# A change to a kernel

A Trainium2 kernel in raw Bass. Each change is traced through the code before it is run; then its result is given, and at the end why.

## The inputs

From the reference program:

~~~python
kernel_name = 'mk_sandwich_d1_jaxref_r8_1c7572'
~~~

The reference program's inputs, by name, type and shape:

~~~text
L0_attn_hidden_states: float32 [2, 1024, 128]
L0_attn_W_basis: float32 [64, 128]
L0_attn_W_v: float32 [128, 128]
L0_attn_b_v: float32 [128]
L0_attn_W_o: float32 [128, 128]
L0_attn_b_o: float32 [128]
L0_ffn_gate_w: float32 [64, 128]
L0_ffn_gate_bias: float32 [64]
L0_ffn_Wg: float32 [64, 88, 128]
L0_ffn_Wu: float32 [64, 88, 128]
L0_ffn_Wd: float32 [64, 128, 88]
L0_ffn_Sg: float32 [176, 128]
L0_ffn_Su: float32 [176, 128]
L0_ffn_Sd: float32 [128, 176]
~~~

## The kernel

This version passes the check below. Parts that the changes do not touch are left out, as marked.

~~~python
from contextlib import ExitStack
import numpy as np
import concourse.bass as bass
from concourse import mybir
F32 = mybir.dt.float32
F32R = mybir.dt.float32r
ACT = mybir.ActivationFunctionType
ALU = mybir.AluOpType
AX = mybir.AxisListType
P = 128
EXPERTS = 64
GROUPS = 8
TOP_GROUPS = 4
ROUTED_SCALE = 2.5
EPS = 1e-5
MASKED = -1e30
TAKEN = -3e38
NO_SCORE = 3e38
PACK = 8
PER_CHUNK = P // PACK
def build(nc, x, w_basis_t, w_v, b_v, w_o_t, b_o, gate_w_t, gate_bias, w_experts, w_shared_up,
          w_shared_down, out):
    batches, seq, C = x.shape
    R = w_basis_t.shape[1]
    TILES = batches * seq // P
    QUADS = TILES // 4
    QPB = seq // 512
    TPB = seq // P
    ROUNDS, SETS = w_experts.shape[0], w_experts.shape[1]
    SHARED, _, TWO_S = w_shared_up.shape
    SROWS = TWO_S // 2
    SCALE = 1.0 / float(R) ** 0.5
    E = EXPERTS
    GE = E // GROUPS
    assert C == P and QPB == 2 and SETS * PER_CHUNK == E and QUADS == 4
    x_tiles = x.rearrange("b (t p) c -> p (b t) c", p=P)
    out_tiles = out.rearrange("b (t p) c -> p (b t) c", p=P)
    with ExitStack() as ctx:
        def sb(name, shape, dt=F32):
            return ctx.enter_context(nc.sbuf_tensor(name, shape, dt))
        def sem(name):
            return ctx.enter_context(nc.semaphore(name))
        ps = ctx.enter_context(nc.psum_tensor("ps", [P, 8, 512], F32))
# ... lines 44 to 66 left out
        xn_t = sb("xn_t", [P, 2, 512])
        lat_hi = sb("lat_hi", [P, TILES * P], F32R)
        lat_lo = sb("lat_lo", [P, TILES * P], F32R)
        lat_hl = sb("lat_hl", [P, TILES * P], F32R)
        neg_max_t = sb("neg_max_t", [P, 2, 512], F32R)
        wvo_sb = sb("wvo_sb", [P, C])
        vals = sb("vals", [P, TILES, C + 4])
        neg_max = sb("neg_max", [P, TILES])
        arena = sb("arena", [P, 2 * TPB * 512])
        exp_t = arena[:, :].rearrange("p (k j n) -> p k j n", k=2, j=TPB)
        hid, gated, up_w = (arena[:, n:n + 1024].rearrange("p (k n) -> p k n", k=2)
                            for n in (0, 1024, 2048))
        half = TPB * 512
        y_t = arena[:, half:half + 512 * QUADS].rearrange("p (q n) -> p q n", n=512)
        row_sum_inv = sb("row_sum_inv", [P, TILES])
        att = sb("att", [P, 2, 4, C])
        xn2 = sb("xn2", [P, 4, C])
        x2_t = sb("x2_t", [P, 512])
        x_hi = sb("x_hi", [P, TILES * P], F32R)
        x_lo = sb("x_lo", [P, TILES * P], F32R)
        scores = sb("scores", [P, 2, 4, E])
        choice = sb("choice", [P, 2, 4, E])
        big = [sb(f"big{n}", [P, 4 * GROUPS, 4 >> n]) for n in range(3)]
        small = [sb(f"small{n}", [P, 4 * GROUPS, 4 >> n]) for n in range(3)]
        low_big = sb("low_big", [P, 4 * GROUPS, 2])
        group_score = sb("group_score", [P, 4, GROUPS])
        group_top = sb("group_top", [P, 4, 8])
        group_find = sb("group_find", [P, 4, 8])
        group_left = sb("group_left", [P, 4, GROUPS])
        group_in = sb("group_in", [P, 4, GROUPS])
        masked = sb("masked", [P, 4, E])
        top8 = sb("top8", [P, 4, 8])
        left = sb("left", [P, 4, E])
        route = sb("route", [P, 4, E])
        route_x = sb("route_x", [P, 4, E, PACK])
        wsum = sb("wsum", [P, 4])
        winv = sb("winv", [P, 4])
        route_w = sb("route_w", [P, SETS, TILES * P])
        sh_raw = sb("sh_raw", [P, SHARED, 3 * P])
        sh_hi = sb("sh_hi", [P, SHARED, 3 * P], F32R)
        sh_lo = sb("sh_lo", [P, SHARED, 3 * P], F32R)
        w_raw = sb("w_raw", [P, SETS, 3 * P])
        w_hi = sb("w_hi", [P, SETS, 3 * P], F32R)
        w_lo = sb("w_lo", [P, SETS, 3 * P], F32R)
        hid_hi = lat_hl[:, 0:1024].rearrange("p (k n) -> p k n", k=2)
        hid_lo = lat_hi[:, 0:1024].rearrange("p (k n) -> p k n", k=2)
        s_x = [sem(f"x_loaded{q}") for q in range(QUADS)]
        s_w = sem("small_weights_loaded")
        s_const = sem("constants_made")
        s_pool = sem("pool_step")
        s_dve = sem("dve_step")
        s_act = sem("act_step")
        s_var = sem("variance_ready")
        s_rstd = sem("rstd_ready")
        s_xn = sem("xn_ready")
        s_xn_tp = sem("xn_transposed_psum")
        s_xn_t = sem("xn_t_ready")
        s_lat = sem("latent_psum")
        s_lhi = sem("lat_hi_ready")
        s_llo = sem("lat_lo_ready")
        s_wvop = sem("wvo_psum")
        s_wvo = sem("wvo_ready")
        s_vp = sem("vals_psum")
        s_v = sem("vals_ready")
        s_rows = sem("score_rows_psum")
        s_max = sem("row_max_ready")
        s_mrow = sem("max_row_psum")
        s_mhi = sem("neg_max_hi_ready")
        s_mlo = sem("neg_max_t_ready")
        s_cols = sem("score_cols_psum")
        s_exp = sem("exp_ready")
        s_pv = sem("att_psum")
        s_att = sem("att_ready")
        s_xn2 = sem("xn2_ready")
        s_x2p = sem("x2_t_psum")
        s_x2 = sem("x2_t_ready")
        s_xhi = sem("x_hi_ready")
        s_xlo = sem("x_lo_ready")
        s_lg = sem("logits_psum")
        s_sc = sem("scores_ready")
        s_choice = sem("choice_ready")
        s_gin = sem("groups_chosen")
        s_masked = sem("masked_ready")
        s_route = sem("route_ready")
        s_rx = sem("route_x_ready")
# ... lines 152 to 157 left out
        s_whi = sem("w_hi_ready")
# ... lines 159 to 164 left out
        s_hid = sem("hidden_ready")
        s_hhi = sem("hidden_hi_ready")
        s_hlo = sem("hidden_lo_ready")
        s_down = sem("down_done")
        s_yt = sem("y_t_ready")
        s_yp = sem("y_psum")
        s_y = sem("y_ready")
        s_out = sem("out_stored")
        W_LOADS = 8
        def stage(name):
            if name[0] in "ABCGK":
                return name[0], int(name[1]), int(name[2])
            return name[0], int(name[1:]), 0
        ORDER = [stage(name) for name in (
            "S0 P0 S1 S2 Q0 P1 A00 A01 A02 Q1 A03 V0 A10 M0 P2 B00 S3 B01 A11 Q2 B02 B03 V1 A12 "
            "C00 A13 C01 M1 A20 P3 V2 B10 D0 Q3 B11 L0 V3 A21 B12 B13 A22 B14 B15 A23 B16 B17 X0 "
            "M2 C10 A30 C11 D1 B20 Y0 B21 A31 X1 A32 B22 B23 C20 L1 E0 A33 F0 C21 Y1 M3 H0 R0 R1 "
            "B30 B31 J0 B32 E1 B33 D2 B34 I0 B35 B36 B37 O0 K00 F1 X2 C30 H1 Z0 J1 C31 Y2 K01 D3 "
            "W0 G00 I1 G01 Z1 Z2 O1 R2 W1 R3 E2 F2 X3 W2 Z3 Y3 K10 Z4 K11 H2 W3 E3 F3 J2 Z5 I2 O2 "
            "W4 G10 G11 K20 H3 K21 J3 W5 G20 Z6 G21 I3 W6 Z7 O3 W7 Z8 Z9 W8 K30 Z10 W9 Z11 W10 "
            "Z12 W11 Z13 K31 W12 G30 Z14 W13 Z15 W14 G31 Z16 W15 Z17 W16 Z18 W17 Z19 W18 Z20 W19 "
            "Z21 W20 Z22 W21 R4 Z23 W22 R5 "
        ).split()]
        def keys_of(q):
            return 4 * (q % QPB) + 4
        def cols_before(q):
            return sum(keys_of(k) for k in range(q))
        def stage_before(at, kinds):
            found = [st for st in ORDER[:at] if st[0] in kinds]
            return found[-1] if found else None
        NORMS = [st[:2] for st in ORDER if st[0] in "SDX"]
        def buffer_of(what, q):
            return q % 2 + (0 if what == "S" else 2)
        FIRST = []
        for quads in ((0,), (1, 2), (3,)):
            FIRST += [(q, c, False) for q in quads for c in range(SHARED)]
            FIRST += [(q, c, True) for q in quads for c in range(SETS)]
        FIRST_STEPS = len(FIRST)
        SHARED_STEPS = QUADS * SHARED
        def weighted(s):
            if not isinstance(s, int) or s >= FIRST_STEPS:
                return s - (SHARED_STEPS - 1)
            return sum(routed for _, _, routed in FIRST[:s + 1])
        def is_routed(s):
            return not isinstance(s, int) or s >= FIRST_STEPS or FIRST[s][2]
        STEPS0 = SHARED_STEPS
        PER_ROUND = 4 * SETS
        ALL_STEPS = STEPS0 + ROUNDS * PER_ROUND
        LAG = 2
        AHEAD = 2
        WD = 2 * P
        def gate_bank(k):
            return 4 if k % 2 == 0 else 2
        Y_OUT = 4 + LAG
        Y_TURN = Y_OUT + 1
        Y_STATS = Y_OUT + 2
        Y_NORM = Y_OUT + 3
        def quads_at(k, stage):
            return [q for q in range(QUADS) if k == 4 * q + stage]
        LAST_S = ALL_STEPS - PER_ROUND
        TAIL = range(4 * QUADS + Y_NORM)
        def acc_bank(q):
            return (6, 7, 0, 1)[q]
        def last_user(c):
            return max(s for s in range(FIRST_STEPS) if FIRST[s][1:] == (c, True))
        def free_at(r, c):
            return (r - 1) * PER_ROUND + (STEPS0 + 4 * c + 6)
        def norm_on_pool(what, q):
            return (what == "P" and q >= 2) or (what == "Y" and q < 2)
        def later(s, n):
            return not isinstance(s, int) or s >= n
        block = ctx.enter_context(nc.Block())
        @block.sync
        def _(sp):
            sp.dma_start(x_sb[:, 0:4, :], x_tiles[:, 0:4, :]).then_inc(s_x[0], 16)
            for half in range(2):
                sp.dma_start(wb_sb[:, R * half:R * half + R], w_basis_t).then_inc(s_w, 16)
            sp.dma_start(wv_sb[:], w_v).then_inc(s_w, 16)
            sp.dma_start(wo_sb[:], w_o_t).then_inc(s_w, 16)
            sp.dma_start(bv_sb[:], b_v).then_inc(s_w, 16)
            sp.dma_start(bo_sb[:], b_o.to_broadcast([P, C])).then_inc(s_w, 16)
            sp.dma_start(gw_sb[:], gate_w_t).then_inc(s_w, 16)
            sp.dma_start(gb_sb[:], gate_bias.to_broadcast([P, E])).then_inc(s_w, 16)
            for q in range(1, QUADS):
                sp.dma_start(x_sb[:, 4 * q:4 * q + 4, :],
                             x_tiles[:, 4 * q:4 * q + 4, :]).then_inc(s_x[q], 16)
            for c in range(SHARED):
                sp.dma_start(sh_raw[:, c, 0:2 * SROWS], w_shared_up[c]).then_inc(s_shl, 16)
                sp.dma_start(sh_raw[0:SROWS, c, WD:WD + P], w_shared_down[c]).then_inc(s_shl, 16)
            for c in range(SETS):
                sp.dma_start(w_raw[:, c, :], w_experts[0, c]).then_inc(s_wl[c], 16)
            with sp.Fori(0, ROUNDS - 1) as r:
                for c in range(SETS):
                    sp.wait_ge(s_whi, r * SETS + (c + 1))
                    sp.wait_ge(s_wlo, r * SETS + (c + 1))
                    sp.dma_start(w_raw[:, c, :], w_experts[r + 1, c]).then_inc(s_wl[c], 16)
            for q in range(QUADS):
                sp.wait_ge(s_y, q + 1)
                sp.dma_start(out_tiles[:, 4 * q:4 * q + 4, :],
                             x_sb[:, 4 * q:4 * q + 4, :]).then_inc(s_out, 16)
            sp.wait_ge(s_out, 16 * QUADS)
        @block.gpsimd
        def _(pool):
            g = nc.gpsimd
            steps = [0]
            def link(ins):
                steps[0] += 1
                ins.then_inc(s_pool, 1)
                pool.wait_ge(s_pool, steps[0])
# ... lines 274 to 290 left out
            def low_part(q):
                pool.wait_ge(s_x2, q + 1)
                pool.wait_ge(s_xhi, q + 1)
                own = slice(512 * q, 512 * q + 512)
                g.tensor_tensor(x_lo[:, own], x2_t[:, :], x_hi[:, own],
                                ALU.subtract).then_inc(s_xlo, 1)
            def inv_sqrt(n, k):
                if n:
                    pool.wait_ge(s_rstd, n)
                pool.wait_ge(s_var, n + 1)
                link(g.tensor_scalar(var_e[:], mv[:, k, :, 1], EPS, None, ALU.add))
                g.tensor_tensor(rstd[:, k], var_e[:], minus_half[:], ALU.pow).then_inc(s_rstd, 1)
            def hidden(k, s):
                pool.wait_ge(s_gated, s + 1)
                pool.wait_ge(s_upw, weighted(s))
                if not is_routed(s - 1):
                    pool.wait_ge(s_hid, s)
                pool.wait_ge(s_hlo, s - 1)
                g.tensor_tensor(hid[:, k, :], gated[:, k, :], up_w[:, k, :],
                                ALU.mult).then_inc(s_hid, 1)
            def scale(n, k, src, dst):
                pool.wait_ge(s_rstd, n + 1)
                for t in range(4):
                    ins = g.tensor_scalar(dst(t), src(t), mv[:, k, t, 0:1], rstd[:, k, t:t + 1],
                                          ALU.subtract, ALU.mult)
                return ins
            def add_bias(q):
                pool.wait_ge(s_sc, q + 1)
                pool.wait_ge(s_w, 16 * W_LOADS)
                if q >= 2:
                    pool.wait_ge(s_gin, q - 1)
                    pool.wait_ge(s_masked, q - 1)
                g.tensor_tensor(choice[:, q % 2], scores[:, q % 2],
                                gb_sb[:, :].unsqueeze(1).to_broadcast([P, 4, E]),
                                ALU.add).then_inc(s_choice, 1)
            def mask_groups(q):
                pool.wait_ge(s_gin, q + 1)
                if q:
                    pool.wait_ge(s_route, q)
                g.tensor_tensor(masked[:].rearrange("p t (g k) -> p t g k", k=GE),
                                choice[:, q % 2].rearrange("p t (g k) -> p t g k", k=GE),
                                group_in[:, :, :].unsqueeze(3).to_broadcast([P, 4, GROUPS, GE]),
                                ALU.mult).then_inc(s_masked, 1)
            for what, q, _ in ORDER:
                if what in "SDX":
                    inv_sqrt(NORMS.index((what, q)), buffer_of(what, q))
                elif what == "P" and norm_on_pool(what, q):
                    pool.wait_ge(s_xn_tp, q - 1)
                    pool.wait_ge(s_xn, q)
                    scale(NORMS.index(("S", q)), q % 2, lambda t: x_sb[:, 4 * q + t, :],
                          lambda t: xn[:, q % 2, t, :]).then_inc(s_xn, 1)
                elif what == "Y" and norm_on_pool(what, q):
                    if q >= 1:
                        pool.wait_ge(s_x2p, q)
# ... lines 345 to 350 left out
                elif what == "L":
# ... lines 352 to 354 left out
                    g.tensor_tensor(sh_lo[0:SROWS, q, WD:WD + P],
                                    sh_raw[0:SROWS, q, WD:WD + P],
                                    sh_hi[0:SROWS, q, WD:WD + P],
                                    ALU.subtract).then_inc(s_shlo, 1)
                elif what == "R" and q < SETS:
                    pool.wait_ge(s_whi, q + 1)
                    g.tensor_tensor(w_lo[:, q, :], w_raw[:, q, :], w_hi[:, q, :],
                                    ALU.subtract).then_inc(s_wlo, 1)
                elif what == "E":
                    low_part(q)
                elif what == "Z" and q == 0:
                    pool.wait_ge(s_pv, 2 * (QUADS - 1))
                    g.memset(hid, 0.0).then_inc(s_hid0, 1)
                elif what == "Z" and is_routed(q):
                    hidden(q % 2, q)
            with pool.Fori(1, ROUNDS - 1) as r:
                for k in range(PER_ROUND):
                    hidden(k % 2, r * PER_ROUND + (STEPS0 + k))
            for k in TAIL:
                if k < PER_ROUND:
                    hidden(k % 2, LAST_S + k)
                for q in quads_at(k, Y_STATS):
                    inv_sqrt(len(NORMS) + q, 2 + q % 2)
        @block.scalar
        def _(act):
            a = nc.scalar
            def keep_xn_t(q):
                act.wait_ge(s_xn_tp, q + 1)
                if q >= 2:
                    act.wait_ge(s_lat, q - 1)
                    act.wait_ge(s_vp, q - 1)
                a.copy(xn_t[:, q % 2, :], ps[:, 0, :]).then_inc(s_xn_t, 1)
            def keep_latent(q):
                own = slice(512 * q, 512 * q + 512)
                act.wait_ge(s_lat, q + 1)
                a.copy(lat_hi[:, own], ps[:, 1, :])
                a.copy(lat_hl[0:R, own], ps[0:R, 1, :]).then_inc(s_lhi, 1)
            def keep_values(q):
                act.wait_ge(s_vp, q + 1)
                a.copy(vals[:, 4 * q:4 * q + 4, 0:C],
                       ps[:, 7, :].rearrange("p (t c) -> p t c", t=4)).then_inc(s_v, 1)
            def max_row(q):
                act.wait_ge(s_mrow, q + 1)
                if q >= 2:
                    act.wait_ge(s_cols, cols_before(q - 1))
                a.copy(neg_max_t[:, q % 2, :], ps[:, 1, :]).then_inc(s_mhi, 1)
            def exp_cols(q, j):
                d = j - (keys_of(q) - 4)
                act.wait_ge(s_cols, cols_before(q) + j + 1)
                if q >= 2 and j == 0:
                    act.wait_ge(s_pv, 2 * q - 2)
                lo = P * max(d, 0)
                a.activation(exp_t[:, q % 2, j, lo:512],
                             ps[:, 4 + (cols_before(q) + j) % 2, lo:512], ACT.Exp,
                             scale=SCALE).then_inc(s_exp, 1)
            def expert_input(q):
                act.wait_ge(s_x2p, q + 1)
                if q >= 1:
                    act.wait_ge(s_lg, q)
                    act.wait_ge(s_xlo, q)
                a.copy(x2_t[:, :], ps[:, 0, :]).then_inc(s_x2, 1)
                a.copy(x_hi[:, 512 * q:512 * q + 512], ps[:, 0, :]).then_inc(s_xhi, 1)
            def keep_logits(q):
                act.wait_ge(s_lg, q + 1)
                if q >= 2:
                    act.wait_ge(s_route, q - 1)
                a.activation(scores[:, q % 2].rearrange("p t e -> p (t e)"), ps[:, 1, 0:4 * E],
                             ACT.Sigmoid).then_inc(s_sc, 1)
            def repeat_route(q, h):
                act.wait_ge(s_route, q + 1)
                if q >= 1:
                    act.wait_ge(s_rtp, SETS * (q - 1) + 2 * h + 2)
                own = slice(E // 2 * h, E // 2 * h + E // 2)
                a.copy(route_x[:, :, own, :],
                       route[:, :, own].unsqueeze(3).to_broadcast([P, 4, E // 2, PACK])
                       ).then_inc(s_rx, 1)
            def keep_route(q, h):
                for g in (2 * h, 2 * h + 1):
                    n = SETS * q + g
                    act.wait_ge(s_rtp, n + 1)
                    a.copy(route_w[:, g, 512 * q:512 * q + 512],
                           ps[:, 2 + n % 2, :]).then_inc(s_rw, 1)
            def split_hi(c, loads, used):
                act.wait_ge(s_wl[c], 16 * loads)
                if used is not None:
                    act.wait_ge(s_down, used + 1)
                a.copy(w_hi[:, c, :], w_raw[:, c, :]).then_inc(s_whi, 1)
            def gate(k, s, rows=P):
                act.wait_ge(s_gate, s + 1)
                if later(s, 2):
                    act.wait_ge(s_hid, s - 1)
                a.activation(gated[0:rows, k % 2, :], ps[0:rows, gate_bank(k), :],
                             ACT.Silu).then_inc(s_gated, 1)
            def hidden_hi(k, s):
                act.wait_ge(s_hid, s + 1)
                if later(s, 2):
                    act.wait_ge(s_down, s - 1)
                a.copy(hid_hi[:, k % 2, :], hid[:, k % 2, :]).then_inc(s_hhi, 1)
            act.wait_ge(s_wvop, 1)
            a.copy(wvo_sb[:], ps[:, 7, 0:C]).then_inc(s_wvo, 1)
            for what, q, n in ORDER:
                if what == "P":
                    keep_xn_t(q)
                elif what == "Q":
                    keep_latent(q)
                elif what == "V":
                    keep_values(q)
                elif what == "M":
                    max_row(q)
                elif what == "B":
                    exp_cols(q, n)
                elif what == "E":
                    expert_input(q)
                elif what == "K":
                    repeat_route(q, n)
                elif what == "G":
                    keep_route(q, n)
                elif what == "F":
                    keep_logits(q)
                elif what == "L":
                    act.wait_ge(s_shl, 16 * 2 * SHARED)
                    a.copy(sh_hi[:, q, 0:2 * SROWS],
                           sh_raw[:, q, 0:2 * SROWS]).then_inc(s_shhi, 1)
                    a.copy(sh_hi[0:SROWS, q, WD:WD + P],
                           sh_raw[0:SROWS, q, WD:WD + P]).then_inc(s_shhi, 1)
                elif what == "R":
                    split_hi(q % SETS, q // SETS + 1, last_user(q - SETS) if q >= SETS else None)
                elif what == "Z":
                    gate(q, q, P if is_routed(q) else SROWS)
                elif what == "W":
                    hidden_hi(q, q)
            with act.Fori(1, ROUNDS - 1) as r:
                for k in range(PER_ROUND):
                    s = r * PER_ROUND + (STEPS0 + k)
                    gate(k, s)
                    hidden_hi(k - 1, s - 1)
                    c = k // 4 + AHEAD
                    if k % 4 == 1:
                        split_hi(c % SETS, r + (1 + c // SETS), free_at(r, c))
            for k in TAIL:
                if k < PER_ROUND:
                    gate(k, LAST_S + k)
                if k <= PER_ROUND:
                    hidden_hi(k - 1, LAST_S + k - 1)
                c = k + AHEAD
                if c < SETS:
                    split_hi(c, ROUNDS, LAST_S - PER_ROUND + 4 * c + 3)
                for q in quads_at(k, Y_OUT):
                    act.wait_ge(s_down, LAST_S + 4 * q + 4)
                    a.copy(y_t[:, q, :], ps[:, acc_bank(q), :]).then_inc(s_yt, 1)
        @block.vector
        def _(dve):
            v = nc.vector
            steps = [0]
            def link(ins):
                steps[0] += 1
                ins.then_inc(s_dve, 1)
                dve.wait_ge(s_dve, steps[0])
            def statistics(k, src):
                if made[0]:
                    dve.wait_ge(s_var, made[0])
                made[0] += 1
                for t in range(4):
                    ins = v.bn_stats(stats[:, t, :], src(t))
                link(ins)
                for t in range(4):
                    ins = v.bn_aggr(mv[:, k, t, :], stats[:, t, :])
                ins.then_inc(s_var, 1)
            made = [0]
            def scale(n, k, src, dst):
                dve.wait_ge(s_rstd, n + 1)
                for t in range(4):
                    ins = v.tensor_scalar(dst(t), src(t), mv[:, k, t, 0:1], rstd[:, k, t:t + 1],
                                          ALU.subtract, ALU.mult)
                return ins
            def flat(t3):
                return t3.rearrange("p a b -> p (a b)")
            def latent_lo(q):
                own = slice(512 * q, 512 * q + 512)
                dve.wait_ge(s_lhi, q + 1)
                link(v.tensor_tensor(lat_lo[:, own], ps[:, 1, :], lat_hi[:, own], ALU.subtract))
                v.tensor_copy(lat_hl[R:2 * R, own], lat_lo[R:2 * R, own]).then_inc(s_llo, 1)
            def row_max(q, r):
                i = keys_of(q) - 4 + r
                first = 2 + (r % 2 if q % QPB == 0 else 0)
                rows = ps[:, first:4, :].rearrange("p a b -> p (a b)")
                dve.wait_ge(s_rows, 4 * q + r + 1)
                v.tensor_reduce(neg_max[:, 4 * q + r:4 * q + r + 1], rows[:, 0:P * i + P],
                                AX.X, ALU.max, negate=True).then_inc(s_max, 1)
            def max_row_lo(q):
                dve.wait_ge(s_mhi, q + 1)
                low = neg_max_t[R:P, q % 2, :]
                v.tensor_tensor(low, ps[R:P, 1, :], low, ALU.subtract).then_inc(s_mlo, 1)
            def divide(q, h):
                dve.wait_ge(s_pv, 2 * q + h + 1)
                bank = ps[:, 7, :].rearrange("p (t c) -> p t c", t=2)
                inv = row_sum_inv[:, 4 * q + 2 * h:4 * q + 2 * h + 2]
                link(v.reciprocal(inv, bank[:, :, C]))
                for t in range(2):
                    ins = v.scalar_tensor_tensor(
                        out=att[:, q % 2, 2 * h + t, :], in0=bank[:, t, 0:C],
                        scalar=inv[:, t:t + 1], in1=bo_sb[:], op0=ALU.mult, op1=ALU.add)
                ins.then_inc(s_att, 1)
            def norm_x(q):
                scale(NORMS.index(("S", q)), q % 2, lambda t: x_sb[:, 4 * q + t, :],
                      lambda t: xn[:, q % 2, t, :]).then_inc(s_xn, 1)
            def add_attention(q):
                own = slice(4 * q, 4 * q + 4)
                link(scale(NORMS.index(("D", q)), 2 + q % 2, lambda t: att[:, q % 2, t, :],
                           lambda t: x1_sb[:, 4 * q + t, :]))
                link(v.tensor_tensor(x1_sb[:, own, :], x1_sb[:, own, :], x_sb[:, own, :],
                                     ALU.add))
                statistics(2 + q % 2, lambda t: x1_sb[:, 4 * q + t, :])
            def norm_x1(q):
                if q >= 1:
                    dve.wait_ge(s_x2p, q)
                scale(NORMS.index(("X", q)), 2 + q % 2, lambda t: x1_sb[:, 4 * q + t, :],
                      lambda t: xn2[:, t, :]).then_inc(s_xn2, 1)
# ... lines 573 to 591 left out
            def choose_groups(q):
                if q:
                    dve.wait_ge(s_masked, q)
                for t in range(4):
                    ins = v.max(group_top[:, t, :], group_score[:, t, :])
                link(ins)
                link(v.tensor_copy(group_find[:, :, 0:TOP_GROUPS], group_top[:, :, 0:TOP_GROUPS]))
                for t in range(4):
                    ins = v.match_replace(group_left[:, t, :], group_find[:, t, :],
                                          group_score[:, t, :], TAKEN)
                link(ins)
                tt(group_in[:], group_left[:], group_score[:], ALU.not_equal).then_inc(s_gin, 1)
            def choose_experts(q):
                dve.wait_ge(s_masked, q + 1)
                for t in range(4):
                    ins = v.max(top8[:, t, :], masked[:, t, :])
                link(ins)
                for t in range(4):
                    ins = v.match_replace(left[:, t, :], top8[:, t, :], masked[:, t, :], TAKEN)
                link(ins)
            def weigh_experts(q):
                k = q % 2
                link(v.tensor_tensor(left[:], left[:], masked[:], ALU.not_equal))
                link(v.tensor_tensor(left[:], left[:], scores[:, k], ALU.mult))
                link(v.tensor_reduce(wsum[:], left[:], AX.X, ALU.add))
                link(v.tensor_scalar(wsum[:], wsum[:], 1e-20, 1.0 / ROUTED_SCALE, ALU.add,
                                     ALU.mult))
                link(v.reciprocal(winv[:], wsum[:]))
                if q >= 1:
                    dve.wait_ge(s_rx, 2 * q)
                v.tensor_tensor(route[:], left[:],
                                winv[:, :].unsqueeze(2).to_broadcast([P, 4, E]),
                                ALU.mult).then_inc(s_route, 1)
            def split_lo(c, n, loads, used):
                dve.wait_ge(s_wl[c], 16 * loads)
                dve.wait_ge(s_whi, n + 1)
                dve.wait_ge(s_down, used + 1)
                v.tensor_tensor(w_lo[:, c, :], w_raw[:, c, :], w_hi[:, c, :],
                                ALU.subtract).then_inc(s_wlo, 1)
            def weigh(k, s, q, group):
                dve.wait_ge(s_up, s + 1)
                if later(s, 2):
                    dve.wait_ge(s_hid, s - 1)
                v.tensor_tensor(up_w[:, k % 2, :], ps[:, gate_bank(k) + 1, :],
                                route_w[:, group, 512 * q:512 * q + 512],
                                ALU.mult).then_inc(s_upw, 1)
            def hidden_lo(k, s):
                dve.wait_ge(s_hhi, s + 1)
                if later(s, 2):
                    dve.wait_ge(s_down, s - 1)
                v.tensor_tensor(hid_lo[:, k % 2, :], hid[:, k % 2, :], hid_hi[:, k % 2, :],
                                ALU.subtract).then_inc(s_hlo, 1)
            for what, q, n in ORDER:
                if what == "S":
                    dve.wait_ge(s_x[q], 16)
                    if q >= 2:
                        dve.wait_ge(s_xn, q - 1)
                    statistics(q % 2, lambda t: x_sb[:, 4 * q + t, :])
                elif what == "P" and not norm_on_pool(what, q):
                    norm_x(q)
                elif what == "Q":
                    latent_lo(q)
                    if q == 0:
                        dve.wait_ge(s_wvop, 2)
                        link(tt(bo_sb[:], bo_sb[:], ps[:, 6, 0:C], ALU.add))
                elif what == "A":
                    row_max(q, n)
                elif what == "M":
                    max_row_lo(q)
                elif what == "C":
                    divide(q, n)
                elif what == "D":
                    dve.wait_ge(s_att, 2 * q + 2)
                    if q >= 2:
                        dve.wait_ge(s_xn2, q - 1)
                    statistics(2 + q % 2, lambda t: att[:, q % 2, t, :])
                elif what == "X":
                    add_attention(q)
                elif what == "Y" and not norm_on_pool(what, q):
                    norm_x1(q)
                elif what == "H":
                    score_groups(q)
                elif what == "J":
                    choose_groups(q)
                elif what == "I":
                    choose_experts(q)
                elif what == "O":
                    weigh_experts(q)
                elif what == "R" and q >= SETS:
                    split_lo(q % SETS, q, q // SETS + 1,
                             last_user(q - SETS))
                elif what == "Z" and is_routed(q):
                    quad, c, _ = FIRST[q]
                    dve.wait_ge(s_rw, SETS * (quad + 1))
                    weigh(q, q, quad, c)
                elif what == "Z":
                    dve.wait_ge(s_hid0, 1)
                    dve.wait_ge(s_gated, q + 1)
                    dve.wait_ge(s_up, q + 1)
                    if q >= 1:
                        dve.wait_ge(s_hid, q)
                    if q >= 2:
                        dve.wait_ge(s_hlo, q - 1)
                    tt(hid[0:SROWS, q % 2, :], gated[0:SROWS, q % 2, :],
                       ps[0:SROWS, gate_bank(q) + 1, :], ALU.mult).then_inc(s_hid, 1)
                elif what == "W":
                    hidden_lo(q, q)
            dve.wait_ge(s_rw, SETS * QUADS)
            with dve.Fori(1, ROUNDS - 1) as r:
                for k in range(PER_ROUND):
                    s = r * PER_ROUND + (STEPS0 + k)
                    weigh(k, s, k % 4, k // 4)
                    hidden_lo(k - 1, s - 1)
                    c = k // 4 + AHEAD
                    if k % 4 == 1:
                        split_lo(c % SETS, r * SETS + c, r + (1 + c // SETS), free_at(r, c))
            for k in TAIL:
                if k < PER_ROUND:
                    weigh(k, LAST_S + k, k // 4, k % 4)
                if k <= PER_ROUND:
                    hidden_lo(k - 1, LAST_S + k - 1)
                c = k + AHEAD
                if c < SETS:
                    split_lo(c, (ROUNDS - 1) * SETS + c, ROUNDS,
                             LAST_S - PER_ROUND + 4 * c + 3)
                for q in quads_at(k, Y_STATS):
                    dve.wait_ge(s_yp, q + 1)
                    dve.wait_ge(s_xn2, QUADS)
                    statistics(2 + q % 2, lambda t: ps[:, acc_bank(q), P * t:P * t + P])
                for q in quads_at(k, Y_NORM):
                    own = slice(4 * q, 4 * q + 4)
                    link(scale(len(NORMS) + q, 2 + q % 2,
                               lambda t: ps[:, acc_bank(q), P * t:P * t + P],
                               lambda t: x_sb[:, 4 * q + t, :]))
                    v.tensor_tensor(flat(x_sb[:, own, :]), flat(x_sb[:, own, :]),
                                    flat(x1_sb[:, own, :]), ALU.add).then_inc(s_y, 1)
        @block.tensor
        def _(pe):
            t_ = nc.tensor
            def bank_free(at, kinds, last):
                st = stage_before(at, kinds)
                if st:
                    pe.wait_ge(last[st[0]], st[1] + 1)
            def turn_xn(q, at):
                bank_free(at, "PE", {"P": s_xn_t, "E": s_xhi})
                pe.wait_ge(s_xn, q + 1)
                for t in range(4):
                    mm = t_.transpose(ps[:, 0, P * t:P * t + P], xn[:, q % 2, t, :], ident[:])
                mm.then_inc(s_xn_tp, 1)
            def bank7_free(at):
                st = stage_before(at, "VC")
                if st:
                    what, q, h = st
                    if what == "C":
                        pe.wait_ge(s_att, 2 * q + h + 1)
                    else:
                        pe.wait_ge(s_v, q + 1)
            def bank1_free(at):
                bank_free(at, "QMF", {"Q": s_llo, "M": s_mlo, "F": s_sc})
            def banks23_user(at):
                users = [st for st in ORDER[:at]
                         if st[0] in "AG" or (st[0] == "Z" and st[1] % 2 == 1)]
                return users[-1] if users else None
            def banks23_free(at, rows=None):
                st = banks23_user(at)
                if st and st[0] == "Z":
                    pe.wait_ge(s_gated, st[1] + 1)
                    if is_routed(st[1]):
                        pe.wait_ge(s_upw, weighted(st[1]))
                    else:
                        pe.wait_ge(s_hid, st[1] + 1)
                elif st and st[0] == "A":
                    done = 4 * st[1] + st[2] + 1
                    if rows and rows[0] % QPB == 0 and rows[1] > 0:
                        done -= 1
                    if done:
# ... lines 768 to 770 left out
            def latent(q, at):
                pe.wait_ge(s_xn_t, q + 1)
                bank1_free(at)
                t_.matmul(ps[:, 1, :], wb_sb[:], xn_t[:, q % 2, :], start=True,
                          stop=True).then_inc(s_lat, 1)
            def values(q, at):
                pe.wait_ge(s_xn_t, q + 1)
                pe.wait_ge(s_wvo, 1)
                bank7_free(at)
                for t in range(4):
                    mm = t_.matmul(ps[:, 7, P * t:P * t + P], xn_t[:, q % 2, P * t:P * t + P],
                                   wvo_sb[:], start=True, stop=True)
                mm.then_inc(s_vp, 1)
            def score_rows(q, r, at):
# ... lines 785 to 788 left out
                first = 2 + (r % 2 if q % QPB == 0 else 0)
                own = lat_hl[:, 512 * q + P * r:512 * q + P * r + P]
                for lo in range(0, P * i + P, 512):
                    w = min(512, P * i + P - lo)
                    keys = slice(base + lo, base + lo + w)
                    o = ps[:, first + lo // 512, :]
                    t_.matmul(o[:, 0:w], own, lat_hi[:, keys], start=True, stop=False)
                    mm = t_.matmul(o[:, 0:w], own, lat_lo[:, keys], start=False, stop=True)
                mm = t_.matmul(o[:, w - P:w], ident_r[:], mask_rows, start=False, stop=True,
                               skip_group_check=True)
                mm.then_inc(s_rows, 1)
            def max_row(q, at):
                bank1_free(at)
                pe.wait_ge(s_max, 4 * q + 4)
                for r in range(4):
                    mm = t_.matmul(ps[:, 1, P * r:P * r + P],
                                   neg_max[:, 4 * q + r:4 * q + r + 1].to_broadcast([P, P]),
                                   ident[:], start=True, stop=True)
                mm.then_inc(s_mrow, 1)
            def score_cols(q, j):
# ... lines 809 to 815 left out
                o = ps[:, 4 + n % 2, lo:512]
                keys = lat_hl[:, base + P * j:base + P * j + P]
                cols = slice(512 * q + lo, 512 * q + 512)
                t_.matmul(o, keys, lat_hi[:, cols], start=True, stop=False)
                t_.matmul(o, keys, lat_lo[:, cols], start=False, stop=False)
                mm = t_.matmul(o, pick[:], neg_max_t[:, q % 2, lo:512], start=False, stop=True)
# ... lines 822 to 825 left out
            def weigh_values(q, h, at):
                pe.wait_ge(s_v, q + 1)
                pe.wait_ge(s_exp, cols_before(q) + keys_of(q))
                bank7_free(at)
                for r in (2 * h, 2 * h + 1):
                    i = keys_of(q) - 4 + r
                    for j in range(i + 1):
                        mm = t_.matmul(ps[:, 7, 256 * (r % 2):256 * (r % 2) + C + 1],
                                       exp_t[:, q % 2, j, P * r:P * r + P],
                                       vals[:, (q // QPB) * TPB + j, 0:C + 1], start=(j == 0),
                                       stop=(j == i))
                mm.then_inc(s_pv, 1)
            def expert_input(q, at):
                bank_free(at, "PE", {"P": s_xn_t, "E": s_xhi})
                pe.wait_ge(s_xn2, q + 1)
                for t in range(4):
                    mm = t_.transpose(ps[:, 0, P * t:P * t + P], xn2[:, t, :], ident[:])
                mm.then_inc(s_x2p, 1)
            def logits(q, at):
                bank1_free(at)
                pe.wait_ge(s_x2, q + 1)
                for t in range(4):
                    mm = t_.matmul(ps[:, 1, E * t:E * t + E], x2_t[:, P * t:P * t + P], gw_sb[:],
                                   start=True, stop=True)
                mm.then_inc(s_lg, 1)
            def turn_route(q, h, at):
                pe.wait_ge(s_rx, 2 * q + h + 1)
                follows = banks23_user(at) == ("G", q, 0)
                if not follows:
                    banks23_free(at)
                for g in (2 * h, 2 * h + 1):
                    n = SETS * q + g
                    if follows:
                        pe.wait_ge(s_rw, n - 1)
                    for t in range(4):
                        mm = t_.transpose(
                            ps[:, 2 + n % 2, P * t:P * t + P],
                            route_x[:, t, PER_CHUNK * g:PER_CHUNK * (g + 1), :]
                            .rearrange("p e k -> p (e k)"), ident[:])
                    mm.then_inc(s_rtp, 1)
            def products(out_, hi, lo, mhi, mlo, start, stop):
                t_.matmul(out_, hi, mhi, start=start, stop=False)
                t_.matmul(out_, hi, mlo, start=False, stop=False)
                return t_.matmul(out_, lo, mhi, start=False, stop=stop)
            def gate_up(k, s, q, whi, wlo, n):
                g = gate_bank(k)
                cols = slice(512 * q, 512 * q + 512)
                if later(s, 2):
                    pe.wait_ge(s_gated, s - 1)
                products(ps[0:n, g, :], whi[:, 0:n], wlo[:, 0:n], x_hi[:, cols],
                         x_lo[:, cols], True, True).then_inc(s_gate, 1)
                if later(s, 2):
                    if is_routed(s - 2):
                        pe.wait_ge(s_upw, weighted(s - 2))
                    else:
                        pe.wait_ge(s_hid, s - 1)
                products(ps[0:n, g + 1, :], whi[:, n:2 * n], wlo[:, n:2 * n],
                         x_hi[:, cols], x_lo[:, cols], True, True).then_inc(s_up, 1)
            def down(k, s, q, whi, wlo, n, start=False, stop=False):
                pe.wait_ge(s_hlo, s + 1)
                products(ps[:, acc_bank(q), :], whi[0:n, WD:WD + P], wlo[0:n, WD:WD + P],
                         hid_hi[0:n, k % 2, :], hid_lo[0:n, k % 2, :], start,
                         stop).then_inc(s_down, 1)
            def first_weights(s):
                _, c, routed = FIRST[s]
                return (w_hi[:, c, :], w_lo[:, c, :], P) if routed else (
                    sh_hi[:, c, :], sh_lo[:, c, :], SROWS)
            def first_gate_up(s, at):
                q, c, routed = FIRST[s]
                if s == 0:
                    pe.wait_ge(s_exp, cols_before(QUADS))
                if routed:
                    pe.wait_ge(s_wlo, c + 1)
                else:
                    pe.wait_ge(s_shlo, 2 * (c + 1))
                pe.wait_ge(s_xlo, q + 1)
                if s % 2 == 1:
                    banks23_free(at)
                gate_up(s, s, q, *first_weights(s))
            def first_down(s):
                q, c, routed = FIRST[s]
                starts = not routed and c == 0
                if starts:
                    if q == 0:
                        pe.wait_ge(s_att, 1)
                    elif q == 1:
                        pe.wait_ge(s_att, 2 * QUADS)
                    elif q == 2:
                        pe.wait_ge(s_xhi, QUADS)
                    else:
                        pe.wait_ge(s_sc, QUADS)
                down(s, s, q, *first_weights(s), start=starts)
            pe.wait_ge(s_w, 16 * W_LOADS)
            t_.matmul(ps[:, 7, 0:C], wv_sb[:], wo_sb[:], start=True, stop=True).then_inc(s_wvop, 1)
            t_.matmul(ps[:, 6, 0:C], bv_sb[:, 0:1].to_broadcast([P, P]), wo_sb[:], start=True,
                      stop=True).then_inc(s_wvop, 1)
            pe.wait_ge(s_const, 1)
            for at, (what, q, n) in enumerate(ORDER):
                if what == "P":
                    turn_xn(q, at)
                elif what == "Q":
                    latent(q, at)
                elif what == "V":
                    values(q, at)
                elif what == "A":
                    score_rows(q, n, at)
                elif what == "M":
                    max_row(q, at)
                elif what == "B":
                    score_cols(q, n)
                elif what == "C":
                    weigh_values(q, n, at)
                elif what == "E":
                    expert_input(q, at)
                elif what == "G":
                    turn_route(q, n, at)
                elif what == "F":
                    logits(q, at)
                elif what == "Z":
                    first_gate_up(q, at)
                elif what == "W" and q >= 1:
                    first_down(q - 1)
            pe.wait_ge(s_rw, SETS * QUADS)
            def round_steps(r, first=False):
                for k in range(PER_ROUND):
                    s = r * PER_ROUND + (STEPS0 + k)
                    c = k // 4
                    if k % 4 == 0:
                        pe.wait_ge(s_wlo, r * SETS + (c + 1))
                    gate_up(k, s, k % 4, w_hi[:, c, :], w_lo[:, c, :], P)
                    if first and k < LAG:
                        first_down(FIRST_STEPS - LAG + k)
                    else:
                        kd = (k - LAG) % PER_ROUND
                        down(kd, s - LAG, kd % 4, w_hi[:, kd // 4, :], w_lo[:, kd // 4, :], P)
            round_steps(1, first=True)
            with pe.Fori(2, ROUNDS - 1) as r:
                round_steps(r)
            for k in TAIL:
                if k < PER_ROUND:
                    c = k % 4
                    if k < SETS:
                        pe.wait_ge(s_wlo, (ROUNDS - 1) * SETS + c + 1)
                    gate_up(k, LAST_S + k, k // 4, w_hi[:, c, :], w_lo[:, c, :], P)
                kd = k - LAG
                if kd < 0:
                    down(kd, LAST_S + kd, kd % 4, w_hi[:, SETS - 1, :], w_lo[:, SETS - 1, :], P)
                elif kd < PER_ROUND:
                    c = kd % 4
                    down(kd, LAST_S + kd, kd // 4, w_hi[:, c, :], w_lo[:, c, :], P,
                         stop=(c == SETS - 1))
                for q in quads_at(k, Y_TURN):
                    pe.wait_ge(s_yt, q + 1)
                    for t in range(4):
                        mm = t_.transpose(ps[:, acc_bank(q), P * t:P * t + P],
                                          y_t[:, q, P * t:P * t + P], ident[:])
                    mm.then_inc(s_yp, 1)
def kernel(L0_attn_hidden_states, L0_attn_W_basis, L0_attn_W_v, L0_attn_b_v, L0_attn_W_o,
           L0_attn_b_o, L0_ffn_gate_w, L0_ffn_gate_bias, L0_ffn_Wg, L0_ffn_Wu, L0_ffn_Wd,
           L0_ffn_Sg, L0_ffn_Su, L0_ffn_Sd):
    import concourse.bacc as bacc
    from concourse.bass_utils import run_bass_kernel_spmd
    E, I, H = L0_ffn_Wg.shape
# ... lines 989 to 1010 left out
    args = [nc.dram_tensor(f"in_{k}", a.shape, F32, kind="ExternalInput").ap()
            for k, a in arrays.items()]
    out = nc.dram_tensor("out", arrays["x"].shape, F32, kind="ExternalOutput").ap()
    build(nc, *args, out)
    r = run_bass_kernel_spmd(nc, [{f"in_{k}": a for k, a in arrays.items()}], core_ids=[0])
    return r.results[0]["out"]
~~~

## The check

Each version is built for the chip and then run in the instruction-level simulator with its race detector on. The run must end, and the outputs must be finite and agree with the reference within bounds. A version can fail by a data race, a semaphore race, a deadlock, NaN or inf, wrong values, a read of memory that it has not written, or a refusal by the build. The simulator fills memory that was never written with NaN and refuses most reads of bytes that still belong to an earlier tile.

## Change 1, to the kernel above

~~~diff
--- before.py
+++ after.py
@@ -108,8 +108,8 @@
         w_raw = sb("w_raw", [P, SETS, 3 * P])
         w_hi = sb("w_hi", [P, SETS, 3 * P], F32R)
         w_lo = sb("w_lo", [P, SETS, 3 * P], F32R)
-        hid_hi = lat_hl[:, 0:1024].rearrange("p (k n) -> p k n", k=2)
-        hid_lo = lat_hi[:, 0:1024].rearrange("p (k n) -> p k n", k=2)
+        hid_hi = lat_hl[:, :].rearrange("p (k n) -> p k n", k=4)
+        hid_lo = lat_hi[:, :].rearrange("p (k n) -> p k n", k=4)
         s_x = [sem(f"x_loaded{q}") for q in range(QUADS)]
         s_w = sem("small_weights_loaded")
         s_const = sem("constants_made")
@@ -210,7 +210,8 @@
         STEPS0 = SHARED_STEPS
         PER_ROUND = 4 * SETS
         ALL_STEPS = STEPS0 + ROUNDS * PER_ROUND
-        LAG = 2
+        LAG = 3
+        DEEP = 4
         AHEAD = 2
         WD = 2 * P
         def gate_bank(k):
@@ -228,7 +229,7 @@
         def last_user(c):
             return max(s for s in range(FIRST_STEPS) if FIRST[s][1:] == (c, True))
         def free_at(r, c):
-            return (r - 1) * PER_ROUND + (STEPS0 + 4 * c + 6)
+            return (r - 1) * PER_ROUND + (STEPS0 + 4 * c + 3)
         def norm_on_pool(what, q):
             return (what == "P" and q >= 2) or (what == "Y" and q < 2)
         def later(s, n):
@@ -447,9 +448,9 @@
                              ACT.Silu).then_inc(s_gated, 1)
             def hidden_hi(k, s):
                 act.wait_ge(s_hid, s + 1)
-                if later(s, 2):
-                    act.wait_ge(s_down, s - 1)
-                a.copy(hid_hi[:, k % 2, :], hid[:, k % 2, :]).then_inc(s_hhi, 1)
+                if later(s, DEEP):
+                    act.wait_ge(s_down, s - (DEEP - 1))
+                a.copy(hid_hi[:, k % DEEP, :], hid[:, k % 2, :]).then_inc(s_hhi, 1)
             act.wait_ge(s_wvop, 1)
             a.copy(wvo_sb[:], ps[:, 7, 0:C]).then_inc(s_wvo, 1)
             for what, q, n in ORDER:
@@ -637,9 +638,9 @@
                                 ALU.mult).then_inc(s_upw, 1)
             def hidden_lo(k, s):
                 dve.wait_ge(s_hhi, s + 1)
-                if later(s, 2):
-                    dve.wait_ge(s_down, s - 1)
-                v.tensor_tensor(hid_lo[:, k % 2, :], hid[:, k % 2, :], hid_hi[:, k % 2, :],
+                if later(s, DEEP):
+                    dve.wait_ge(s_down, s - (DEEP - 1))
+                v.tensor_tensor(hid_lo[:, k % DEEP, :], hid[:, k % 2, :], hid_hi[:, k % DEEP, :],
                                 ALU.subtract).then_inc(s_hlo, 1)
             for what, q, n in ORDER:
                 if what == "S":
@@ -884,7 +885,7 @@
             def down(k, s, q, whi, wlo, n, start=False, stop=False):
                 pe.wait_ge(s_hlo, s + 1)
                 products(ps[:, acc_bank(q), :], whi[0:n, WD:WD + P], wlo[0:n, WD:WD + P],
-                         hid_hi[0:n, k % 2, :], hid_lo[0:n, k % 2, :], start,
+                         hid_hi[0:n, k % DEEP, :], hid_lo[0:n, k % DEEP, :], start,
                          stop).then_inc(s_down, 1)
             def first_weights(s):
                 _, c, routed = FIRST[s]
@@ -943,8 +944,8 @@
                     logits(q, at)
                 elif what == "Z":
                     first_gate_up(q, at)
-                elif what == "W" and q >= 1:
-                    first_down(q - 1)
+                elif what == "W" and q >= LAG - 1:
+                    first_down(q - (LAG - 1))
             pe.wait_ge(s_rw, SETS * QUADS)
             def round_steps(r, first=False):
                 for k in range(PER_ROUND):
~~~

### Trace

1. The diff, hunk by hunk.
   - `hid_hi` and `hid_lo` become four 512-column slots over all of `lat_hl` and `lat_hi`, instead of two over columns 0:1024.
   - `LAG` goes 2→3 and `DEEP = 4` is new; `Y_OUT`, `Y_TURN`, `Y_STATS`, `Y_NORM` and `TAIL` move with `LAG`.
   - `free_at` ends in `+ 3` instead of `+ 6`; it feeds the `s_down` waits before `w_hi` and `w_lo` are rewritten.
   - `hidden_hi` and `hidden_lo` use slot `k % DEEP` and wait `s_down >= s - 3` once `later(s, 4)`.
   - `down` reads slot `k % DEEP`.
   - In ORDER, stage W issues `first_down(q - 2)` for q >= 2.

2. Constants. QUADS = 4 gives TILES = 16, and QPB = 2 gives seq = 1024. SETS = 64/16 = 4. Stages run Z0..Z23, so FIRST_STEPS = 4*(SHARED+4) = 24 and SHARED = 2. STEPS0 = 8, PER_ROUND = 16, and round r starts at s = 16r + 8. Round 1 starts at 24, equal to FIRST_STEPS. The name `lat_hl` has 16*128 = 2048 columns, so four slots fit exactly and no bytes are added.

3. New slots 2 and 3 cover columns 1024:2048, the latents of quads 2 and 3. Can a hidden write land while scores still read them? `first_gate_up` at s == 0 does `pe.wait_ge(s_exp, cols_before(QUADS))`, so every exp is done, and hence every score column matmul. The A stages all precede Z0 on the PE, where matmuls complete in program order. `hidden_hi` waits on `s_hid`, whose producer waits on `s_gated` and `s_up` from that PE point. The aliasing is ordered.

4. Slot indices. s = 16r + 8 + k, so k % 4 = s % 4. At k = 0, `hidden_hi(-1, 23)` uses -1 % 4 = 3 and 23 % 4 = 3. In the tail kd = -3, -2, -1 gives slots 1, 2, 3, matching steps LAST_S-3..LAST_S-1. Reader and writer agree.

5. Slot reuse. `hidden_hi(s)` waits `s_down >= s - 3`, which is `down(s-4)` finished, the previous reader of slot s % 4. For s = 4 that is `s_down >= 1`. The source `hid` keeps two buffers: Pool `hidden` waits `s_hlo >= s - 1`, so `hidden_lo(s-2)` has read it, and that one followed `hidden_hi(s-2)` through `s_hhi`. Closed.

6. Step coverage of downs. ORDER holds W0..W22, so `first_down(0)`..`first_down(20)` run there. `round_steps(1, first=True)` issues `first_down(24 - 3 + k)` for k = 0, 1, 2, that is 21, 22, 23. At k = 3, kd = 0 and s - LAG = 24. Each step occurs once.

7. Does the longer lag deadlock at R4 or R5? ORDER ends "W21 R4 Z23 W22 R5". R4 is set 0, last_user(0) = 20 (list in step 8), so ACT and DVE wait `s_down >= 21`. The PE passes Z23 (needs `s_gated >= 22` and the up product of step 21 consumed, both earlier) and issues `first_down(20)` at W22, needing `s_hlo >= 21` from W20. R4 is released. R5 is set 1, last user 21, wait `s_down >= 22`. `first_down(21)` sits at round 1, k = 0, after `gate_up(24)`, which needs `s_wlo >= 5` (from R4), `s_gated >= 23` and the product of step 22 consumed. All are available, so R5 is released too. The printed part of `banks23_free` for a Z user waits on Z21 only; its omitted lines belong to an A user.

8. `free_at`. For which rounds is `+ 3` the last reader? For r >= 2 and c = 2: (r-1)*16 + 8 + 8 + 3; r = 2 gives 35, and round 1 uses set 2 in steps 32..35. Exact. For c = 4 (set 0), r = 1: 8 + 16 + 3 = 27, the last of steps 24..27. Exact. For r = 1 and c = 2 or 3, the previous round is FIRST, which has another order:
   - quad 0: shared 0, 1; routed 2..5.
   - quads 1, 2: shared 6..9; routed 10..17.
   - quad 3: shared 18, 19; routed c = 0, 1, 2, 3 at 20, 21, 22, 23.

   So `last_user(2)` is 22 and `last_user(3)` is 23. `free_at(1, 3)` = 8 + 12 + 3 = 23, enough. `free_at(1, 2)` = 8 + 8 + 3 = 19, three steps short. Before the change it was 22.

9. Does some other wait cover `down(22)`? ACT in round 1, k = 1 runs `gate(1, 25)`: `s_gate >= 26` and `s_hid >= 24`. The PE order there is down(21) at k = 0, then the gate and up products of step 25, then down(22). `s_gate >= 26` proves only up to the gate product of 25. Then `hidden_hi(0, 24)`: `s_hid >= 25` and `s_down >= 21`. The Pool producer of `s_hid` 25 waited on `s_gated`, `s_upw` and `s_hlo >= 23`; `hidden_lo(22)` behind it waited `s_down >= 20`. None is down(22). Then `split_hi(2, 2, 19)` waits `s_wl[2] >= 32` and `s_down >= 20`, and copies into `w_hi[:, 2, :]`. SP's load needs only `s_whi >= 3` and `s_wlo >= 3`, both early, so it gives no order either.

10. The reader is `first_down(22)`: `first_weights(22)` gives `w_hi[:, 2, :]`, and `down` reads columns WD:WD+P of `w_hi` and `w_lo`. The ACT copy writes those same bytes. The engines have independent streams, ordered only through semaphores, as the Trainium skill's architecture page states. The DVE side is the same: `weigh(1, 25)` waits `s_up >= 26`, `hidden_lo(0, 24)` waits `s_down >= 21`, then `split_lo` writes `w_lo[:, 2, :]` after `s_whi` and `s_down >= 20`. `s_up >= 26` stands just before down(22) on the PE. Both writes are unordered with the read.

11. Could the loop at r = 1 not run? The PE runs `round_steps(1, first=True)` and then a separate tail round at ROUNDS - 1; distinct rounds 0, 1 and tail need ROUNDS >= 3, so `Fori(1, ROUNDS - 1)` includes r = 1.

12. The tail. c = 2 at k = 0 waits for step LAST_S - 5, already issued. c = 3 at k = 1 waits for step LAST_S - 1, whose down is at PE k = 2 after `gate_up(2)`. That gate_up needs set 2 (split at k = 0) and step 0 consumed, so no cycle. Y_OUT = 7: ACT waits for down(4q + 3), issued at k = 4q + 6, and the turn follows at 4q + 8 behind `s_yt`. For q = 3 the norm is at k = 22, inside `TAIL` of 26. Nothing fails here.

13. Weighing. The slot change, the lag and the tail hold. The shortened `free_at` is wrong for the one reload that follows FIRST: set 2 in round 1 is rewritten after down(19) while down(22) still reads it. Timing may often let down(22) finish first, so values may survive, but no semaphore orders the accesses and the race detector is on. The forecast is a data race on `w_hi[:, 2, 256:384]`, with `w_lo` alike.

Verdict before the run: it fails with a data race (chance of passing: 4 in 100).

### Result

The version failed with a data race.

~~~text
RaceCondition: Single-core race (core 0)
WRITE(w_hi) without proper synchronization with prior op READ(w_hi) which is PE instruction #598, but this WRITE is only synchronized with PE instructions through #593.
Prior Instruction I-3174 :  PE Matmult out=[dt.float32@ps_set+512:[[4096, 128], [1, 512]]] in=[dt.float32r@lat_hi_set+1024:[[2048, 128], [1, 512]], dt.float32r@w_hi_set+1024:[[1536, 128], [1, 128]]] start_tensor_calc=False stop_tensor_calc=False tile_size=(128, 128) tile_position=(0, 0) 
Current Instruction I-941 : ACT TensorCopy wait:S[down_done]>=R[Activation_tmp_938] out=[dt.float32r@w_hi_set+768:[[1536, 128], [1, 384]]] in=[dt.float32@w_raw_set+768:[[1536, 128], [1, 384]]]  update:S[w_hi_ready]++1
~~~

## Trying a fix

Steps 8 to 10 found this fault. READ #598 is the second product of `down(22)`: 1024 = 2*384*2 - 512, the start of column WD of set 2. #593 ends the gate product of step 25. `free_at(1, 2)` must be at least 22, `last_user(2)`, for `w_hi` and `w_lo` alike.

~~~diff
--- before.py
+++ after.py
@@ -230,5 +230,5 @@
             return max(s for s in range(FIRST_STEPS) if FIRST[s][1:] == (c, True))
         def free_at(r, c):
-            return (r - 1) * PER_ROUND + (STEPS0 + 4 * c + 3)
+            return (r - 1) * PER_ROUND + max(STEPS0 + 4 * c + 3, last_user(c % SETS))
         def norm_on_pool(what, q):
             return (what == "P" and q >= 2) or (what == "Y" and q < 2)
~~~

`free_at(1, c)` becomes 22, 23, 27, 31 for c = 2..5, so both rewrites of set 2 wait for `down(22)`. The new risk is a deadlock: the PE issues `down(22)` in round 1 at k = 1 after `gate_up(25)`, which needs only `gated` and `up_w` of step 23, and `s_hlo >= 23` is met before. Later rounds wait for step s - 3, likewise reachable. No space is added; a hidden second fault is the remaining doubt. Chance of passing: 92 in 100.

The patched version passed the check.

The run confirms that waiting for `last_user(2)` removes the race; it was not run on a chip. The patch cures and keeps `+ 3` elsewhere, but for r >= 2 set 2 waits three steps beyond its last reader. The offset 1024 is right, but it comes from set 2 times 384 columns plus `WD` = 256. The four values hold at r = 1. "Later rounds wait for step s - 3" holds for c = 2; c = 3 to 5 wait for s - 6.

## Why change 1 failed

A weight set may be rewritten only after the down product of its last reader, and for the reloads of sets 2 and 3 in round 1 that reader comes from the order of FIRST, not from the loop formula. For set 3 the formula happens to give the same step, 23; for set 2 it gives 19 instead of 22. Before the change, `+ 6` made ACT and DVE wait for `s_down >= 23`. By the Trainium skill's architecture page, engines run in parallel and only semaphores order them. A chip could therefore read new weights in down(22).

The trace in hindsight. The forecast was right. Step 8 decided it, and step 9 showed that no other wait covers down(22). One number in step 9 is false: "`hidden_lo(22)` behind it waited `s_down >= 20`". With `DEEP = 4` the wait is 22 - 3 = 19. The conclusion there stands. The failing run settles that `r = 1` of the loop runs and that the write meets the read. It also shows that ACT got past R4 and R5, which stand before this copy in its stream. By itself it did not settle the doubts about the slots and the tail. The patched version keeps that code and passed. Step 7 said that the omitted lines of `banks23_free` belong to an A user. The page does not show that: `banks23_user` also returns G stages, such as G30 before Z15, and no printed branch waits for them. The finding did not need those lines. Step 13 calls set 2 "the one reload that follows FIRST"; the reload of set 3 in round 1 follows FIRST too, as step 8 says, and its wait is long enough. The message does not name the `w_lo` twin, but the code gives it the same missing wait, and the patch in `free_at` mends both.

To carry over. When a buffer-reuse wait is tightened to the exact last reader, recompute it for the first loop round too, where the preceding unrolled steps may use the sets in another order than the loop formula assumes. Then check which reads the neighbouring waits really cover at the new lag.
